# Preparation, layer-2 and tower work moved earlier in the slot schedule of a three-layer CIN kernel, ahead of each slot's scaling and chaining

A Trainium2 kernel in raw Bass, reviewed for correctness before it was run.

## The reference

~~~python
import numpy as np
import jax
import jax.numpy as jnp
def _softmax(x, axis=-1):
    return jax.nn.softmax(x, axis=axis)
def _gelu(x):
    return jax.nn.gelu(x, approximate=True)
def _silu(x):
    return jax.nn.silu(x)
def _sigmoid(x):
    return jax.nn.sigmoid(x)
def _layernorm(x, axis=-1, eps=1e-05):
    m = jnp.mean(x, axis=axis, keepdims=True)
    v = jnp.var(x, axis=axis, keepdims=True)
    return (x - m) / jnp.sqrt(v + eps)
def _scatter_add(tgt, idx, src, axis=0):
    return tgt.at[idx].add(src)
def _segment_sum(src, seg, n):
    return jax.ops.segment_sum(src, seg, n)
kernel_name = 'mk_dlrm_tower_d1_rec_r8_6bf48a'
def setup_inputs(seed: int=0):
    np.random.seed(seed)
    _w = jnp.asarray
    def _rec_inputs():
        import jax
        import jax.numpy as jnp
        _tk = jax.random.key(seed)
        dense_ctx = jax.random.normal(jax.random.fold_in(_tk, 190), (512, 16), jnp.float32)
        ids = jnp.stack([jax.random.randint(jax.random.fold_in(_tk, 200 + f), (512,), 0, v, jnp.int32) for f, v in enumerate([12500, 1000, 125000, 1000, 125000, 12500, 1000, 125000, 12500, 1000, 12500, 125000, 125000, 125000, 1250, 1000, 125000, 1000, 1250, 12500, 125000, 12500, 125000, 125000, 1000, 1000, 125000, 1000, 1250, 125000, 12500, 125000, 12500, 12500, 12500, 125000, 12500, 12500, 1000])], axis=1)
        tbl_0 = 0.05 * jax.random.normal(jax.random.fold_in(_tk, 500 + 0), (12500, 16), jnp.float32)
        tbl_1 = 0.05 * jax.random.normal(jax.random.fold_in(_tk, 500 + 1), (1000, 16), jnp.float32)
        tbl_2 = 0.05 * jax.random.normal(jax.random.fold_in(_tk, 500 + 2), (125000, 16), jnp.float32)
        tbl_3 = 0.05 * jax.random.normal(jax.random.fold_in(_tk, 500 + 3), (1000, 16), jnp.float32)
        tbl_4 = 0.05 * jax.random.normal(jax.random.fold_in(_tk, 500 + 4), (125000, 16), jnp.float32)
        tbl_5 = 0.05 * jax.random.normal(jax.random.fold_in(_tk, 500 + 5), (12500, 16), jnp.float32)
        tbl_6 = 0.05 * jax.random.normal(jax.random.fold_in(_tk, 500 + 6), (1000, 16), jnp.float32)
        tbl_7 = 0.05 * jax.random.normal(jax.random.fold_in(_tk, 500 + 7), (125000, 16), jnp.float32)
        tbl_8 = 0.05 * jax.random.normal(jax.random.fold_in(_tk, 500 + 8), (12500, 16), jnp.float32)
        tbl_9 = 0.05 * jax.random.normal(jax.random.fold_in(_tk, 500 + 9), (1000, 16), jnp.float32)
        tbl_10 = 0.05 * jax.random.normal(jax.random.fold_in(_tk, 500 + 10), (12500, 16), jnp.float32)
        tbl_11 = 0.05 * jax.random.normal(jax.random.fold_in(_tk, 500 + 11), (125000, 16), jnp.float32)
        tbl_12 = 0.05 * jax.random.normal(jax.random.fold_in(_tk, 500 + 12), (125000, 16), jnp.float32)
        tbl_13 = 0.05 * jax.random.normal(jax.random.fold_in(_tk, 500 + 13), (125000, 16), jnp.float32)
        tbl_14 = 0.05 * jax.random.normal(jax.random.fold_in(_tk, 500 + 14), (1250, 16), jnp.float32)
        tbl_15 = 0.05 * jax.random.normal(jax.random.fold_in(_tk, 500 + 15), (1000, 16), jnp.float32)
        tbl_16 = 0.05 * jax.random.normal(jax.random.fold_in(_tk, 500 + 16), (125000, 16), jnp.float32)
        tbl_17 = 0.05 * jax.random.normal(jax.random.fold_in(_tk, 500 + 17), (1000, 16), jnp.float32)
        tbl_18 = 0.05 * jax.random.normal(jax.random.fold_in(_tk, 500 + 18), (1250, 16), jnp.float32)
        tbl_19 = 0.05 * jax.random.normal(jax.random.fold_in(_tk, 500 + 19), (12500, 16), jnp.float32)
        tbl_20 = 0.05 * jax.random.normal(jax.random.fold_in(_tk, 500 + 20), (125000, 16), jnp.float32)
        tbl_21 = 0.05 * jax.random.normal(jax.random.fold_in(_tk, 500 + 21), (12500, 16), jnp.float32)
        tbl_22 = 0.05 * jax.random.normal(jax.random.fold_in(_tk, 500 + 22), (125000, 16), jnp.float32)
        tbl_23 = 0.05 * jax.random.normal(jax.random.fold_in(_tk, 500 + 23), (125000, 16), jnp.float32)
        tbl_24 = 0.05 * jax.random.normal(jax.random.fold_in(_tk, 500 + 24), (1000, 16), jnp.float32)
        tbl_25 = 0.05 * jax.random.normal(jax.random.fold_in(_tk, 500 + 25), (1000, 16), jnp.float32)
        tbl_26 = 0.05 * jax.random.normal(jax.random.fold_in(_tk, 500 + 26), (125000, 16), jnp.float32)
        tbl_27 = 0.05 * jax.random.normal(jax.random.fold_in(_tk, 500 + 27), (1000, 16), jnp.float32)
        tbl_28 = 0.05 * jax.random.normal(jax.random.fold_in(_tk, 500 + 28), (1250, 16), jnp.float32)
        tbl_29 = 0.05 * jax.random.normal(jax.random.fold_in(_tk, 500 + 29), (125000, 16), jnp.float32)
        tbl_30 = 0.05 * jax.random.normal(jax.random.fold_in(_tk, 500 + 30), (12500, 16), jnp.float32)
        tbl_31 = 0.05 * jax.random.normal(jax.random.fold_in(_tk, 500 + 31), (125000, 16), jnp.float32)
        tbl_32 = 0.05 * jax.random.normal(jax.random.fold_in(_tk, 500 + 32), (12500, 16), jnp.float32)
        tbl_33 = 0.05 * jax.random.normal(jax.random.fold_in(_tk, 500 + 33), (12500, 16), jnp.float32)
        tbl_34 = 0.05 * jax.random.normal(jax.random.fold_in(_tk, 500 + 34), (12500, 16), jnp.float32)
        tbl_35 = 0.05 * jax.random.normal(jax.random.fold_in(_tk, 500 + 35), (125000, 16), jnp.float32)
        tbl_36 = 0.05 * jax.random.normal(jax.random.fold_in(_tk, 500 + 36), (12500, 16), jnp.float32)
        tbl_37 = 0.05 * jax.random.normal(jax.random.fold_in(_tk, 500 + 37), (12500, 16), jnp.float32)
        tbl_38 = 0.05 * jax.random.normal(jax.random.fold_in(_tk, 500 + 38), (1000, 16), jnp.float32)
        _rk = jax.random.fold_in(_tk, 7)
        W_top1 = 0.05 * jax.random.normal(jax.random.fold_in(_tk, 801), (400, 512), jnp.float32)
        W_top2 = 0.0441942 * jax.random.normal(jax.random.fold_in(_tk, 802), (512, 256), jnp.float32)
        W_top3 = 0.0625 * jax.random.normal(jax.random.fold_in(_tk, 803), (256, 1), jnp.float32)
        b_top1 = jnp.zeros((512,), jnp.float32)
        b_top2 = jnp.zeros((256,), jnp.float32)
        return (dense_ctx, ids, tbl_0, tbl_1, tbl_2, tbl_3, tbl_4, tbl_5, tbl_6, tbl_7, tbl_8, tbl_9, tbl_10, tbl_11, tbl_12, tbl_13, tbl_14, tbl_15, tbl_16, tbl_17, tbl_18, tbl_19, tbl_20, tbl_21, tbl_22, tbl_23, tbl_24, tbl_25, tbl_26, tbl_27, tbl_28, tbl_29, tbl_30, tbl_31, tbl_32, tbl_33, tbl_34, tbl_35, tbl_36, tbl_37, tbl_38, W_top1, b_top1, W_top2, b_top2, W_top3)
    dense_ctx, ids, tbl_0, tbl_1, tbl_2, tbl_3, tbl_4, tbl_5, tbl_6, tbl_7, tbl_8, tbl_9, tbl_10, tbl_11, tbl_12, tbl_13, tbl_14, tbl_15, tbl_16, tbl_17, tbl_18, tbl_19, tbl_20, tbl_21, tbl_22, tbl_23, tbl_24, tbl_25, tbl_26, tbl_27, tbl_28, tbl_29, tbl_30, tbl_31, tbl_32, tbl_33, tbl_34, tbl_35, tbl_36, tbl_37, tbl_38, W_top1, b_top1, W_top2, b_top2, W_top3 = _rec_inputs()
    def _L0_rec_setup():
        import jax, jax.numpy as jnp
        import numpy as np
        B, F0, D = (512, 39, 16)
        CIN = [128, 128, 128]
        def _cin_layer(X0, Xi, W, b):
            H = W.shape[0]
            F0_, Fi = (X0.shape[1], Xi.shape[1])
            Wr = W.reshape(H, F0_, Fi)
            return jnp.einsum('hjk,bjd,bkd->bhd', Wr, X0, Xi) + b[None, :, None]
        key = jax.random.key(seed)
        ks = jax.random.split(key, 4)
        x = jax.random.normal(ks[0], (B, F0, D), dtype=jnp.float32)
        fields = [F0] + CIN
        inp = {'embedded_features': x}
        for i in range(len(CIN)):
            cin = F0 * fields[i]
            cout = fields[i + 1]
            kw = jax.random.fold_in(ks[1], i)
            inp[f'W{i}'] = jax.random.normal(kw, (cout, cin), dtype=jnp.float32) / np.sqrt(cin)
            inp[f'b{i}'] = jnp.zeros((cout,), dtype=jnp.float32)
        return inp
    _L0_rec_all = _L0_rec_setup()
    _L0_rec_in = {k: v for k, v in _L0_rec_all.items() if k in ('W0', 'b0', 'W1', 'b1', 'W2', 'b2')}
    del _L0_rec_all
    return {'dense_ctx': dense_ctx, 'ids': ids, 'tbl_0': tbl_0, 'tbl_1': tbl_1, 'tbl_2': tbl_2, 'tbl_3': tbl_3, 'tbl_4': tbl_4, 'tbl_5': tbl_5, 'tbl_6': tbl_6, 'tbl_7': tbl_7, 'tbl_8': tbl_8, 'tbl_9': tbl_9, 'tbl_10': tbl_10, 'tbl_11': tbl_11, 'tbl_12': tbl_12, 'tbl_13': tbl_13, 'tbl_14': tbl_14, 'tbl_15': tbl_15, 'tbl_16': tbl_16, 'tbl_17': tbl_17, 'tbl_18': tbl_18, 'tbl_19': tbl_19, 'tbl_20': tbl_20, 'tbl_21': tbl_21, 'tbl_22': tbl_22, 'tbl_23': tbl_23, 'tbl_24': tbl_24, 'tbl_25': tbl_25, 'tbl_26': tbl_26, 'tbl_27': tbl_27, 'tbl_28': tbl_28, 'tbl_29': tbl_29, 'tbl_30': tbl_30, 'tbl_31': tbl_31, 'tbl_32': tbl_32, 'tbl_33': tbl_33, 'tbl_34': tbl_34, 'tbl_35': tbl_35, 'tbl_36': tbl_36, 'tbl_37': tbl_37, 'tbl_38': tbl_38, 'W_top1': W_top1, 'b_top1': b_top1, 'W_top2': W_top2, 'b_top2': b_top2, 'W_top3': W_top3, 'L0_rec_W0': _L0_rec_in['W0'], 'L0_rec_b0': _L0_rec_in['b0'], 'L0_rec_W1': _L0_rec_in['W1'], 'L0_rec_b1': _L0_rec_in['b1'], 'L0_rec_W2': _L0_rec_in['W2'], 'L0_rec_b2': _L0_rec_in['b2']}
def reference(dense_ctx, ids, tbl_0, tbl_1, tbl_2, tbl_3, tbl_4, tbl_5, tbl_6, tbl_7, tbl_8, tbl_9, tbl_10, tbl_11, tbl_12, tbl_13, tbl_14, tbl_15, tbl_16, tbl_17, tbl_18, tbl_19, tbl_20, tbl_21, tbl_22, tbl_23, tbl_24, tbl_25, tbl_26, tbl_27, tbl_28, tbl_29, tbl_30, tbl_31, tbl_32, tbl_33, tbl_34, tbl_35, tbl_36, tbl_37, tbl_38, W_top1, b_top1, W_top2, b_top2, W_top3, L0_rec_W0, L0_rec_b0, L0_rec_W1, L0_rec_b1, L0_rec_W2, L0_rec_b2):
    import jax
    import jax.numpy as jnp
    def _L0_rec_ref(embedded_features, W0, b0, W1, b1, W2, b2):
        import jax, jax.numpy as jnp
        import numpy as np
        B, F0, D = (512, 39, 16)
        CIN = [128, 128, 128]
        def _cin_layer(X0, Xi, W, b):
            H = W.shape[0]
            F0_, Fi = (X0.shape[1], Xi.shape[1])
            Wr = W.reshape(H, F0_, Fi)
            return jnp.einsum('hjk,bjd,bkd->bhd', Wr, X0, Xi) + b[None, :, None]
        X0 = embedded_features
        Ws = [(W0, b0), (W1, b1), (W2, b2)]
        Xi = X0
        res = []
        for W, b in Ws:
            Xi = _cin_layer(X0, Xi, W, b)
            res.append(Xi.sum(axis=2))
        return jnp.concatenate(res, axis=1)
    e = jnp.stack([tbl_0[ids[:, 0]], tbl_1[ids[:, 1]], tbl_2[ids[:, 2]], tbl_3[ids[:, 3]], tbl_4[ids[:, 4]], tbl_5[ids[:, 5]], tbl_6[ids[:, 6]], tbl_7[ids[:, 7]], tbl_8[ids[:, 8]], tbl_9[ids[:, 9]], tbl_10[ids[:, 10]], tbl_11[ids[:, 11]], tbl_12[ids[:, 12]], tbl_13[ids[:, 13]], tbl_14[ids[:, 14]], tbl_15[ids[:, 15]], tbl_16[ids[:, 16]], tbl_17[ids[:, 17]], tbl_18[ids[:, 18]], tbl_19[ids[:, 19]], tbl_20[ids[:, 20]], tbl_21[ids[:, 21]], tbl_22[ids[:, 22]], tbl_23[ids[:, 23]], tbl_24[ids[:, 24]], tbl_25[ids[:, 25]], tbl_26[ids[:, 26]], tbl_27[ids[:, 27]], tbl_28[ids[:, 28]], tbl_29[ids[:, 29]], tbl_30[ids[:, 30]], tbl_31[ids[:, 31]], tbl_32[ids[:, 32]], tbl_33[ids[:, 33]], tbl_34[ids[:, 34]], tbl_35[ids[:, 35]], tbl_36[ids[:, 36]], tbl_37[ids[:, 37]], tbl_38[ids[:, 38]]], axis=1)
    z = _L0_rec_ref(e, L0_rec_W0, L0_rec_b0, L0_rec_W1, L0_rec_b1, L0_rec_W2, L0_rec_b2)
    z = z.reshape(z.shape[0], -1)
    h = jnp.concatenate([z, dense_ctx], axis=1)
    h = jnp.maximum(h @ W_top1 + b_top1, 0.0)
    h = jnp.maximum(h @ W_top2 + b_top2, 0.0)
    y = h @ W_top3
    return y
_drawn_inputs = setup_inputs
def setup_inputs(seed=0):
    import zlib
    import numpy as np
    out = dict(_drawn_inputs(seed))
    spreads = {'b_top1': (0.0, 0.1),
     'b_top2': (0.0, 0.1),
     'L0_rec_b0': (0.0, 0.1),
     'L0_rec_b1': (0.0, 0.1),
     'L0_rec_b2': (0.0, 0.1)}
    factors = {'tbl_0': 8.0,
     'tbl_1': 5.868,
     'tbl_2': 5.364,
     'tbl_3': 6.789,
     'tbl_4': 8.0,
     'tbl_5': 8.0,
     'tbl_6': 8.0,
     'tbl_7': 6.86,
     'tbl_8': 8.0,
     'tbl_9': 8.0,
     'tbl_10': 8.0,
     'tbl_11': 6.856,
     'tbl_12': 8.0,
     'tbl_13': 8.0,
     'tbl_14': 4.286,
     'tbl_15': 5.528,
     'tbl_16': 8.0,
     'tbl_17': 8.0,
     'tbl_18': 8.0,
     'tbl_19': 6.095,
     'tbl_20': 7.27,
     'tbl_21': 8.0,
     'tbl_22': 8.0,
     'tbl_23': 8.0,
     'tbl_24': 8.0,
     'tbl_25': 7.318,
     'tbl_26': 6.029,
     'tbl_27': 8.0,
     'tbl_28': 8.0,
     'tbl_29': 8.0,
     'tbl_30': 6.613,
     'tbl_31': 6.39,
     'tbl_32': 8.0,
     'tbl_33': 6.508,
     'tbl_34': 8.0,
     'tbl_35': 7.584,
     'tbl_36': 8.0,
     'tbl_37': 6.34,
     'tbl_38': 8.0,
     'L0_rec_W0': 3.206}
    for name, (base, spread) in spreads.items():
        noise = np.random.default_rng([zlib.crc32(name.encode()), seed]).standard_normal(out[name].shape)
        drawn = base * np.exp(spread * noise) if base else spread * noise
        out[name] = jnp.asarray(drawn.astype(out[name].dtype))
    for name, factor in factors.items():
        out[name] = (out[name] * factor).astype(out[name].dtype)
    return out
~~~

## The kernel before

This version passed the check below.

~~~python
import concourse.bass as bass
from concourse import mybir
from contextlib import ExitStack
FP32 = mybir.dt.float32
FP32R = mybir.dt.float32r
BF16 = mybir.dt.bfloat16
INT32 = mybir.dt.int32
ALU = mybir.AluOpType
ACT = mybir.ActivationFunctionType
AX = mybir.AxisListType
B, F, D, H, CTX = 512, 39, 16, 128, 16
TOP1, TOP2 = 512, 256
BLOCK_B, MACRO_B, TILE_B = 128, 32, 8
BLOCKS = B // BLOCK_B
MACROS = BLOCK_B // MACRO_B
TILES = MACRO_B // TILE_B
COLS = MACRO_B * D
SHIFTS = (F + 1) // 2
STACK = 3
ROWS = STACK * F
GROUPS = -(-SHIFTS // STACK)
GROUP_ROWS = [F * min(STACK, SHIFTS - STACK * k) for k in range(GROUPS)]
QUADS = 10
S_COLUMNS, S_FACTOR = 3, 5
S_PAIR = [7 + 3 * k for k in range(GROUPS)]
S_ADD = [s + 5 for s in S_PAIR]
S_SPLIT, S_TRANSPOSE = 27, (31, 35)
Q_LAYER2 = 3
S_Z3, S_Z3_STEP, S_H1, S_H2, S_Y = 16, 5, 26, 30, 34
QUAD_J = [list(range(36, 39))] + [list(range(4 * q, 4 * q + 4)) for q in range(9)]
SLOTS = TILES * QUADS
RING = 4
GJ = F + 1
C1 = TOP1 // 128
C2 = TOP2 // 128
W1_PARTS = 3
U_BLOCK = MACROS * SLOTS
TILES_BLOCK = MACROS * TILES
GATHER_BLOCK = 16 * F
CHAIN_TILE = 20
A_TILE = 5
GATHER_TILES = 10
SUM_TILE = 4
def need(engine, sem, value):
    if isinstance(value, int) and value <= 0:
        return
    engine.wait_ge(sem, value)
def build(nc, tables, ids, consts_bf, mask_d, w0_d, w1_d, w2_d, b1_d, cols_d, wt1_d, wt2_d, ctx_d, out):
    with ExitStack() as ctx:
        def sb(name, shape, dt=FP32):
            return ctx.enter_context(nc.sbuf_tensor(name, shape, dt))
        def bank(name):
            return ctx.enter_context(nc.psum_tensor(name, [128, 512], FP32))
        def sem(name):
            return ctx.enter_context(nc.semaphore(name))
        idx = sb("idx", [128, F], INT32)
        emb = sb("emb", [128, F * D])
        rest = sb("rest", [128, D, F])
        parts = sb("parts", [128, D, ROWS], BF16)
        x0s = sb("x0s", [ROWS, BLOCK_B, D], BF16)
        consts = sb("consts", [128, 128 + (GROUPS + 1) * ROWS + F], BF16)
        ident = consts[:, 0:128]
        sel_a_w = consts[0:ROWS, 128:128 + ROWS]
        sel_b_w = [consts[0:ROWS, 128 + (k + 1) * ROWS:128 + (k + 1) * ROWS + GROUP_ROWS[k]]
                   for k in range(GROUPS)]
        sel_i = consts[0:ROWS, 128 + (GROUPS + 1) * ROWS:128 + (GROUPS + 1) * ROWS + F]
        mask = sb("mask", [128, TILE_B])
        w0ab = sb("w0ab", [ROWS, 2, GROUPS, H])
        w0 = sb("w0", [ROWS, GROUPS, H])
        w1h = sb("w1h", [H, F * H], FP32R)
        w1l = sb("w1l", [H, F * H], FP32R)
        w2 = sb("w2", [H, F, H])
        g_all = sb("g_all", [H, GJ, BLOCK_B])
        w1_raw = g_all[:, 0:F, :].rearrange("k j h -> k (j h)")
        b1 = sb("b1", [128, H])
        cols = sb("cols", [128, C1 + 2 * C2 + 2])
        b2d = sb("b2d", [128, 1])
        wt1 = sb("wt1", [128, 3, TOP1])
        wt1c = sb("wt1c", [CTX, TOP1])
        wt2 = sb("wt2", [128, C1, TOP2])
        ctxt = sb("ctxt", [CTX, B])
        fac_a = sb("fac_a", [ROWS, COLS])
        z0 = sb("z0", [ROWS, 2, COLS])
        x1f = sb("x1f", [H, COLS])
        x1h = sb("x1h", [H, 2, COLS], FP32R)
        x1l = sb("x1l", [H, 2, COLS], FP32R)
        x0t = sb("x0t", [128, 2, TILES, GJ])
        bd = sb("bd", [128, TILES, TILE_B, GJ])
        start = sb("start", [128, 2, 3, H])
        prod = sb("prod", [128, 2, 4, 4 * H])
        psum_a = sb("psum_a", [128, 2, 4 * H])
        chain = sb("chain", [128, 2, 4, H])
        total = sb("total", [128, 2, 4 * H])
        half = sb("half", [128, 2 * H])
        x2t = sb("x2t", [128, 2, H])
        z1 = sb("z1", [H, B])
        z2 = sb("z2", [H, BLOCK_B])
        z3 = sb("z3", [H, BLOCK_B])
        h1 = sb("h1", [128, C1, BLOCK_B])
        h2 = sb("h2", [128, C2, BLOCK_B])
        y = sb("y", [1, B])
        bt1 = [cols[:, c:c + 1] for c in range(C1)]
        bt2 = [cols[:, C1 + c:C1 + c + 1] for c in range(C2)]
        wt3 = [cols[:, C1 + C2 + c:C1 + C2 + c + 1] for c in range(C2)]
        b0 = cols[:, C1 + 2 * C2:C1 + 2 * C2 + 1]
        b2 = cols[:, C1 + 2 * C2 + 1:C1 + 2 * C2 + 2]
        p_u = [bank(f"p_u{i}") for i in range(RING)]
        p_sel = bank("p_sel")
        p_x1 = bank("p_x1")
        p_g = bank("p_g")
        p_z = bank("p_z")
        p_tr = p_z[0:ROWS, :].bitcast(BF16)
        idx_in = sem("idx_in")
        consts_in = sem("consts_in")
        mask_in = sem("mask_in")
        w0_in = sem("w0_in")
        w1_in = [sem(f"w1_in{i}") for i in range(W1_PARTS)]
        w2_in = sem("w2_in")
        b1_in = sem("b1_in")
        cols_in = sem("cols_in")
        tower_in = sem("tower_in")
        gathered = sem("gathered")
        ones_set = sem("ones_set")
        w0_summed = sem("w0_summed")
        w1h_made = sem("w1h_made")
        w1l_made = sem("w1l_made")
        b2d_made = sem("b2d_made")
        split_step = sem("split_step")
        tr_full = sem("tr_full")
        x0s_made = sem("x0s_made")
        xt_full = sem("xt_full")
        x0t_made = sem("x0t_made")
        a_full = sem("a_full")
        a_made = sem("a_made")
        b_full = sem("b_full")
        z0_made = sem("z0_made")
        l0_added = sem("l0_added")
        x1f_made = sem("x1f_made")
        x1h_made = sem("x1h_made")
        x1l_made = sem("x1l_made")
        z1_made = sem("z1_made")
        bd_made = sem("bd_made")
        u_full = sem("u_full")
        a_scaled = sem("a_scaled")
        chained = sem("chained")
        summed = sem("summed")
        halved = sem("halved")
        x2_made = sem("x2_made")
        g_full = sem("g_full")
        g_kept = sem("g_kept")
        z3_full = sem("z3_full")
        z3_made = sem("z3_made")
        h1_full = sem("h1_full")
        h1_made = sem("h1_made")
        h2_full = sem("h2_full")
        h2_made = sem("h2_made")
        y_full = sem("y_full")
        y_made = sem("y_made")
        stored = sem("stored")
        block = ctx.enter_context(nc.Block())
        def over_blocks(engine, body):
            body(0, False, True)
            with engine.Fori(1, BLOCKS - 1) as n:
                body(n, True, True)
            body(BLOCKS - 1, True, False)
        @block.sync
        def _(sp):
            sp.dma_start(idx[:], ids[0]).then_inc(idx_in, 16)
            sp.dma_start(consts[:], consts_bf).then_inc(consts_in, 16)
            step = F * H // W1_PARTS
            for i in range(W1_PARTS):
                sp.dma_start(w1_raw[:, i * step:(i + 1) * step], w1_d[:, i * step:(i + 1) * step]).then_inc(w1_in[i], 16)
            sp.dma_start(w0ab[:].rearrange("p a k h -> p (a k h)"), w0_d).then_inc(w0_in, 16)
            sp.dma_start(cols[:], cols_d).then_inc(cols_in, 16)
            sp.dma_start(mask[:], mask_d).then_inc(mask_in, 16)
            sp.dma_start(b1[:], b1_d).then_inc(b1_in, 16)
            sp.dma_start(w2[:].rearrange("k j h -> k (j h)"), w2_d).then_inc(w2_in, 16)
            sp.dma_start(wt1[:], wt1_d[0:3 * 128, :].rearrange("(c p) n -> p c n", p=128)).then_inc(tower_in, 16)
            sp.dma_start(wt1c[:], wt1_d[3 * 128:3 * 128 + CTX, :]).then_inc(tower_in, 16)
            sp.dma_start(wt2[:], wt2_d.rearrange("(c p) n -> p c n", p=128)).then_inc(tower_in, 16)
            sp.dma_start(ctxt[:], ctx_d).then_inc(tower_in, 16)
            with sp.Fori(1, BLOCKS) as n:
                sp.wait_ge(gathered, n * GATHER_BLOCK)
                sp.dma_start(idx[:], ids[n]).then_inc(idx_in, 16)
            sp.wait_ge(y_made, BLOCKS)
            sp.dma_start(out.rearrange("b a -> a b"), y[:]).then_inc(stored, 16)
            sp.wait_ge(stored, 16)
        @block.gpsimd
        def _(pool):
            def gather(f):
                nc.gpsimd.indirect_dma_start(
                    out=emb[:, f * D:(f + 1) * D], out_offset=None, in_=tables[f],
                    in_offset=bass.IndirectOffsetOnAxis(ap=idx[:, 0 + f:f + 1], axis=0)).then_inc(gathered, 16)
            def body(n, has_prev, has_next):
                sent = 0
                for tt in range(TILES_BLOCK):
                    T = n * TILES_BLOCK + tt
                    p = tt % 2
                    if has_next and tt == 0:
                        pool.wait_ge(idx_in, 16 * n + 32)
                        pool.wait_ge(split_step, 4 * n + 4)
                    pool.wait_ge(a_scaled, A_TILE * T + 3)
                    need(pool, summed, SUM_TILE * (T - 1))
                    nc.gpsimd.tensor_tensor(out=psum_a[:, p, :], in0=prod[:, p, 0, :], in1=prod[:, p, 1, :],
                                            op=ALU.add).then_inc(summed, 1)
                    if has_next:
                        upto = min(F, -(-F * (tt + 1) // GATHER_TILES))
                        while sent < upto:
                            gather(sent)
                            sent += 1
                    for i in (2, 3):
                        pool.wait_ge(a_scaled, A_TILE * T + 2 + i)
                        pool.wait_ge(summed, SUM_TILE * T + i - 1)
                        nc.gpsimd.tensor_tensor(out=psum_a[:, p, :], in0=psum_a[:, p, :], in1=prod[:, p, i, :],
                                                op=ALU.add).then_inc(summed, 1)
                    pool.wait_ge(summed, SUM_TILE * T + 3)
                    pool.wait_ge(chained, CHAIN_TILE * (T + 1))
                    need(pool, halved, T - 1)
                    nc.gpsimd.tensor_tensor(out=total[:, p, :], in0=psum_a[:, p, :],
                                            in1=chain[:, p].rearrange("p a h -> p (a h)"),
                                            op=ALU.add).then_inc(summed, 1)
            pool.wait_ge(idx_in, 16)
            for f in range(F):
                gather(f)
            over_blocks(pool, body)
        @block.scalar
        def _(act):
            def evac_tr(n, r):
                need(act, b_full, MACROS * GROUPS * n)
                need(act, xt_full, MACROS * n)
                act.wait_ge(tr_full, 2 * n + r + 1)
                nc.scalar.activation(x0s[:, :, 8 * r:8 * r + 8],
                                     p_tr.rearrange("p (d b) -> p b d", d=8), ACT.Copy).then_inc(x0s_made, 1)
            def evac_x0t(M, par):
                act.wait_ge(xt_full, M + 1)
                need(act, chained, CHAIN_TILE * TILES * (M - 1))
                need(act, a_scaled, A_TILE * TILES * (M - 1))
                need(act, bd_made, TILES * (M - 1))
                nc.scalar.activation(x0t[:, par, :, 0:F],
                                     p_sel[:, 0:TILES * GJ].rearrange("p (t j) -> p t j", j=GJ)[:, :, 0:F],
                                     ACT.Copy).then_inc(x0t_made, 1)
            def evac_a(M):
                act.wait_ge(a_full, M + 1)
                need(act, z0_made, GROUPS * M)
                nc.scalar.activation(fac_a[:], p_sel[0:ROWS, :], ACT.Copy).then_inc(a_made, 1)
            def evac_x1(M, par):
                act.wait_ge(l0_added, GROUPS * (M + 1))
                need(act, z1_made, M)
                need(act, x1l_made, M)
                need(act, x1h_made, M)
                nc.scalar.activation(x1f[:], p_x1[:], ACT.Identity, bias=b0).then_inc(x1f_made, 1)
            def make_x1h(M, par):
                act.wait_ge(x1f_made, M + 1)
                need(act, u_full, SLOTS * (M - 1))
                nc.scalar.activation(x1h[:, par, :], x1f[:], ACT.Copy).then_inc(x1h_made, 1)
            def keep_g(T, tt):
                act.wait_ge(g_full, T + 1)
                nc.scalar.activation(g_all[:, :, TILE_B * tt:TILE_B * (tt + 1)],
                                     p_g[:, 0:TILE_B * GJ].rearrange("h (b j) -> h j b", j=GJ),
                                     ACT.Copy).then_inc(g_kept, 1)
            def scale_quad(T, tt, q):
                p, par, t = tt % 2, (tt // TILES) % 2, tt % TILES
                act.wait_ge(u_full, QUADS * T + q + 1)
                if q == 0:
                    need(act, chained, CHAIN_TILE * (T - 2) + 4)
                    dst = start[:, p].rearrange("p a h -> p (a h)")
                else:
                    need(act, summed, SUM_TILE * (T - 2) + 3)
                    dst = prod[:, p, q // 2 - 1, :]
                u = p_u[(QUADS * tt + q) % RING]
                for i, j in enumerate(QUAD_J[q]):
                    last = nc.scalar.activation(dst[:, i * H:(i + 1) * H], u[:, i * H:(i + 1) * H], ACT.Copy,
                                                scale=x0t[:, par, t, j:j + 1])
                last.then_inc(a_scaled, 1)
            def tower_z(n):
                act.wait_ge(z3_full, n + 1)
                need(act, h1_full, n)
                nc.scalar.activation(z3[:], p_z[:, 0:BLOCK_B], ACT.Identity, bias=b2d[:]).then_inc(z3_made, 1)
                act.wait_ge(g_kept, TILES_BLOCK * (n + 1))
                nc.scalar.activation(z2[:], g_all[:, F, :], ACT.Copy).then_inc(z3_made, 1)
            def tower_h1(n):
                act.wait_ge(h1_full, n + 1)
                need(act, h2_full, n)
                for c in range(C1):
                    nc.scalar.activation(h1[:, c, :], p_z[:, c * BLOCK_B:(c + 1) * BLOCK_B], ACT.Relu,
                                         bias=bt1[c]).then_inc(h1_made, 1)
            def tower_h2(n):
                act.wait_ge(h2_full, n + 1)
                need(act, y_full, n)
                for c in range(C2):
                    nc.scalar.activation(h2[:, c, :], p_z[:, c * BLOCK_B:(c + 1) * BLOCK_B], ACT.Relu,
                                         bias=bt2[c]).then_inc(h2_made, 1)
            def tower_y(n):
                act.wait_ge(y_full, n + 1)
                nc.scalar.activation(y[0:1, bass.ds(BLOCK_B * n, BLOCK_B)], p_z[0:1, 0:BLOCK_B],
                                     ACT.Copy).then_inc(y_made, 1)
            def body(n, has_prev, has_next):
                for m in range(MACROS):
                    M = n * MACROS + m
                    prepares = has_next or m < MACROS - 1
                    act.wait_ge(x0t_made, M + 1)
                    for s in range(SLOTS):
                        tt = m * TILES + s // QUADS
                        q = s % QUADS
                        T = n * TILES_BLOCK + tt
                        if q % 2 == 0:
                            scale_quad(T, tt, q)
                        if has_next and m == MACROS - 2 and s - 1 in S_TRANSPOSE:
                            evac_tr(n + 1, S_TRANSPOSE.index(s - 1))
                        if prepares and s == S_COLUMNS + 1:
                            evac_x0t(M + 1, (m + 1) % 2)
                        if prepares and s == S_FACTOR + 1:
                            evac_a(M + 1)
                        if prepares and s == S_ADD[-1] + 1:
                            evac_x1(M + 1, (m + 1) % 2)
                            make_x1h(M + 1, (m + 1) % 2)
                        if q == Q_LAYER2 + 1 and (has_prev or tt > 1):
                            if tt == 2:
                                need(act, z3_made, 2 * n)
                            keep_g(T - 2, (tt - 2) % TILES_BLOCK)
                        if has_prev and m == 0:
                            if s == S_Z3 + 7:
                                tower_z(n - 1)
                            if s == S_H1 + 1:
                                tower_h1(n - 1)
                            if s == S_H2 + 1:
                                tower_h2(n - 1)
                            if s == S_Y + 1:
                                tower_y(n - 1)
            step = F * H // W1_PARTS
            for i in range(W1_PARTS):
                act.wait_ge(w1_in[i], 16)
                nc.scalar.activation(w1h[:, i * step:(i + 1) * step], w1_raw[:, i * step:(i + 1) * step],
                                     ACT.Copy).then_inc(w1h_made, 1)
            act.wait_ge(cols_in, 16)
            nc.scalar.mul(b2d[:], b2, float(D)).then_inc(b2d_made, 1)
            act.wait_ge(b2d_made, 1)
            act.wait_ge(ones_set, 1)
            evac_tr(0, 0)
            evac_tr(0, 1)
            evac_x0t(0, 0)
            evac_a(0)
            evac_x1(0, 0)
            make_x1h(0, 0)
            act.wait_ge(w1l_made, W1_PARTS)
            over_blocks(act, body)
            n = BLOCKS - 1
            for tt in (TILES_BLOCK - 2, TILES_BLOCK - 1):
                keep_g(TILES_BLOCK * n + tt, tt)
            tower_z(n)
            tower_h1(n)
            tower_h2(n)
            tower_y(n)
        @block.vector
        def _(dve):
            def split_block(n):
                rows = emb[:].rearrange("p (j d) -> p d j", d=D)
                dve.wait_ge(gathered, GATHER_BLOCK * (n + 1))
                need(dve, tr_full, 2 * n)
                nc.vector.tensor_copy(parts[:, :, 0:F], rows).then_inc(split_step, 1)
                dve.wait_ge(split_step, 4 * n + 1)
                nc.vector.tensor_tensor(out=rest[:], in0=rows, in1=parts[:, :, 0:F],
                                        op=ALU.subtract).then_inc(split_step, 1)
                dve.wait_ge(split_step, 4 * n + 2)
                nc.vector.tensor_copy(parts[:, :, F:2 * F], rest[:]).then_inc(split_step, 1)
                dve.wait_ge(split_step, 4 * n + 3)
                nc.vector.tensor_tensor(out=parts[:, :, 2 * F:3 * F], in0=rest[:], in1=parts[:, :, F:2 * F],
                                        op=ALU.subtract).then_inc(split_step, 1)
            def product(M, k):
                rows = GROUP_ROWS[k]
                dve.wait_ge(a_made, M + 1)
                dve.wait_ge(b_full, GROUPS * M + k + 1)
                need(dve, l0_added, GROUPS * M + max(k - 1, 0))
                nc.vector.tensor_tensor(out=z0[0:rows, k % 2, :], in0=p_sel[0:rows, :], in1=fac_a[0:rows, :],
                                        op=ALU.mult).then_inc(z0_made, 1)
            def make_x1l(M, par):
                dve.wait_ge(x1h_made, M + 1)
                need(dve, u_full, SLOTS * (M - 1))
                nc.vector.tensor_tensor(out=x1l[:, par, :], in0=x1f[:], in1=x1h[:, par, :].bitcast(FP32),
                                        op=ALU.subtract).then_inc(x1l_made, 1)
                nc.vector.tensor_reduce(out=z1[:, bass.ds(M * MACRO_B, MACRO_B)],
                                        in_=x1f[:].rearrange("h (b d) -> h b d", d=D),
                                        op=ALU.add, axis=AX.X).then_inc(z1_made, 1)
            def make_bd(T, tt):
                par, t = (tt // TILES) % 2, tt % TILES
                need(dve, g_full, T - 3)
                nc.vector.tensor_tensor(
                    out=bd[:, t], in0=x0t[:, par, t].unsqueeze(1).to_broadcast([128, TILE_B, GJ]),
                    in1=mask[:].unsqueeze(2).to_broadcast([128, TILE_B, GJ]), op=ALU.mult).then_inc(bd_made, 1)
            def chain_quad(T, tt, q):
                p, par, t = tt % 2, (tt // TILES) % 2, tt % TILES
                k = q // 2
                dve.wait_ge(u_full, QUADS * T + q + 1)
                if k == 0:
                    dve.wait_ge(a_scaled, A_TILE * T + 1)
                    need(dve, summed, SUM_TILE * (T - 1))
                u = p_u[(QUADS * tt + q) % RING]
                for i, j in enumerate(QUAD_J[q]):
                    if k == 0:
                        add = b1[:] if i == 0 else start[:, p, i - 1, :]
                    else:
                        add = chain[:, p, i, :]
                        dve.wait_ge(chained, CHAIN_TILE * T + 4 * (k - 1) + i + 1)
                    nc.vector.scalar_tensor_tensor(
                        out=chain[:, p, i, :], in0=u[:, i * H:(i + 1) * H], scalar=x0t[:, par, t, j:j + 1],
                        in1=add, op0=ALU.mult, op1=ALU.add).then_inc(chained, 1)
            def fold_half(T, p):
                dve.wait_ge(summed, SUM_TILE * (T + 1))
                need(dve, x2_made, T)
                nc.vector.tensor_tensor(out=half[:], in0=total[:, p, 0:2 * H], in1=total[:, p, 2 * H:4 * H],
                                        op=ALU.add).then_inc(halved, 1)
            def fold_x2(T, p):
                dve.wait_ge(halved, T + 1)
                need(dve, g_full, T - 1)
                nc.vector.tensor_tensor(out=x2t[:, p, :], in0=half[:, 0:H], in1=half[:, H:2 * H],
                                        op=ALU.add).then_inc(x2_made, 1)
            def body(n, has_prev, has_next):
                for m in range(MACROS):
                    M = n * MACROS + m
                    prepares = has_next or m < MACROS - 1
                    dve.wait_ge(x0t_made, M + 1)
                    for s in range(SLOTS):
                        tt = m * TILES + s // QUADS
                        q = s % QUADS
                        T = n * TILES_BLOCK + tt
                        if q % 2 == 1:
                            chain_quad(T, tt, q)
                        if q == 9:
                            make_bd(T, tt)
                        if q == 5 and (has_prev or tt > 0):
                            fold_half(T - 1, (tt + 1) % 2)
                        if q == 7 and (has_prev or tt > 0):
                            fold_x2(T - 1, (tt + 1) % 2)
                        if has_next and m == MACROS - 2 and s == S_SPLIT:
                            split_block(n + 1)
                        for k in range(GROUPS):
                            if prepares and s == S_PAIR[k] + 1:
                                product(M + 1, k)
                        if prepares and s == S_ADD[-1] + 2:
                            make_x1l(M + 1, (m + 1) % 2)
            nc.vector.memset(x0t[:], 1.0).then_inc(ones_set, 1)
            dve.wait_ge(w0_in, 16)
            nc.vector.tensor_tensor(out=w0[:], in0=w0ab[:, 0], in1=w0ab[:, 1], op=ALU.add).then_inc(w0_summed, 1)
            step = F * H // W1_PARTS
            for i in range(W1_PARTS):
                dve.wait_ge(w1h_made, i + 1)
                nc.vector.tensor_tensor(out=w1l[:, i * step:(i + 1) * step], in0=w1_raw[:, i * step:(i + 1) * step],
                                        in1=w1h[:, i * step:(i + 1) * step].bitcast(FP32),
                                        op=ALU.subtract).then_inc(w1l_made, 1)
            dve.wait_ge(mask_in, 16)
            dve.wait_ge(b1_in, 16)
            split_block(0)
            for k in range(GROUPS):
                product(0, k)
            make_x1l(0, 0)
            over_blocks(dve, body)
            T = TILES_BLOCK * BLOCKS - 1
            fold_half(T, T % 2)
            fold_x2(T, T % 2)
        @block.tensor
        def _(pe):
            def transposes(n, r):
                pe.wait_ge(split_step, 4 * n + 4)
                need(pe, x0s_made, 2 * n + r)
                need(pe, y_made, n - 1)
                for d in range(8):
                    last = nc.tensor.transpose(p_tr[:, 128 * d:128 * (d + 1)], parts[:, 8 * r + d, :], ident)
                last.then_inc(tr_full, 1)
            def columns_on_partitions(n, m, M):
                pe.wait_ge(x0s_made, 2 * n + 2)
                need(pe, z0_made, GROUPS * M)
                for t in range(TILES):
                    b = m * MACRO_B + t * TILE_B
                    last = nc.tensor.matmul(p_sel[:, t * GJ:t * GJ + F],
                                            x0s[:, b:b + TILE_B, :].rearrange("p b d -> p (b d)"), sel_i,
                                            start=True, stop=True)
                last.then_inc(xt_full, 1)
            def x0_cols(m):
                return x0s[:, m * MACRO_B:(m + 1) * MACRO_B, :].rearrange("p b d -> p (b d)")
            def select_a(M, m):
                pe.wait_ge(x0t_made, M + 1)
                nc.tensor.matmul(p_sel[0:ROWS, :], sel_a_w, x0_cols(m), start=True, stop=True).then_inc(a_full, 1)
            def select_b(M, m, k):
                if k == 0:
                    pe.wait_ge(a_made, M + 1)
                else:
                    pe.wait_ge(z0_made, GROUPS * M + k)
                nc.tensor.matmul(p_sel[0:GROUP_ROWS[k], :], sel_b_w[k], x0_cols(m),
                                 start=True, stop=True).then_inc(b_full, 1)
            def add_group(M, k):
                pe.wait_ge(z0_made, GROUPS * M + k + 1)
                if k == 0:
                    need(pe, x1f_made, M)
                nc.tensor.matmul(p_x1[:], w0[0:GROUP_ROWS[k], k, :], z0[0:GROUP_ROWS[k], k % 2, :],
                                 start=(k == 0), stop=(k == GROUPS - 1)).then_inc(l0_added, 1)
            def quad(T, tt, q):
                par, t = (tt // TILES) % 2, tt % TILES
                if q % 2 == 0:
                    need(pe, a_scaled, A_TILE * T + q // 2 - 1)
                else:
                    need(pe, chained, CHAIN_TILE * T + 4 * (q // 2 - 1))
                js = QUAD_J[q]
                u = p_u[(QUADS * tt + q) % RING][:, 0:len(js) * H]
                xh = x1h[:, par, t * 128:(t + 1) * 128]
                xl = x1l[:, par, t * 128:(t + 1) * 128]
                wh = w1h[:, js[0] * H:(js[-1] + 1) * H]
                wl = w1l[:, js[0] * H:(js[-1] + 1) * H]
                nc.tensor.matmul(u, xh, wh, start=True, stop=False)
                nc.tensor.matmul(u, xh, wl, start=False, stop=False)
                nc.tensor.matmul(u, xl, wh, start=False, stop=True).then_inc(u_full, 1)
            def layer2(T, tt):
                t, p = tt % TILES, tt % 2
                pe.wait_ge(x2_made, T + 1)
                pe.wait_ge(bd_made, T + 1)
                need(pe, g_kept, T)
                nc.tensor.matmul(p_g[:, 0:TILE_B * GJ], x2t[:, p, :], bd[:, t].rearrange("p b j -> p (b j)"),
                                 start=True, stop=True).then_inc(g_full, 1)
            def tower_z3(n, j0, j1):
                if j0 == 0:
                    pe.wait_ge(g_kept, TILES_BLOCK * (n + 1))
                    pe.wait_ge(w2_in, 16)
                for j in range(j0, j1):
                    last = nc.tensor.matmul(p_z[:, 0:BLOCK_B], w2[:, j, :], g_all[:, j, :],
                                            start=(j == 0), stop=(j == F - 1))
                if j1 == F:
                    last.then_inc(z3_full, 1)
            def tower_1(n):
                pe.wait_ge(z3_made, 2 * (n + 1))
                pe.wait_ge(tower_in, 64)
                pe.wait_ge(z1_made, MACROS * (n + 1))
                for c in range(C1):
                    o = p_z[:, c * BLOCK_B:(c + 1) * BLOCK_B]
                    w = slice(c * 128, (c + 1) * 128)
                    nc.tensor.matmul(o, wt1[:, 0, w], z1[:, bass.ds(BLOCK_B * n, BLOCK_B)], start=True, stop=False)
                    nc.tensor.matmul(o, wt1[:, 1, w], z2[:], start=False, stop=False)
                    nc.tensor.matmul(o, wt1[:, 2, w], z3[:], start=False, stop=False)
                    last = nc.tensor.matmul(o, wt1c[:, w], ctxt[:, bass.ds(BLOCK_B * n, BLOCK_B)],
                                            start=False, stop=True)
                last.then_inc(h1_full, 1)
            def tower_2(n):
                pe.wait_ge(h1_made, C1 * (n + 1))
                for c in range(C2):
                    for i in range(C1):
                        last = nc.tensor.matmul(p_z[:, c * BLOCK_B:(c + 1) * BLOCK_B], wt2[:, i, c * 128:(c + 1) * 128],
                                                h1[:, i, :], start=(i == 0), stop=(i == C1 - 1))
                last.then_inc(h2_full, 1)
            def tower_3(n):
                pe.wait_ge(h2_made, C2 * (n + 1))
                for i in range(C2):
                    last = nc.tensor.matmul(p_z[0:1, 0:BLOCK_B], wt3[i], h2[:, i, :], start=(i == 0), stop=(i == C2 - 1))
                last.then_inc(y_full, 1)
            def prepare(n, m, M, s):
                if s == S_COLUMNS:
                    columns_on_partitions(n, m, M)
                if s == S_FACTOR:
                    select_a(M, m)
                for k in range(GROUPS):
                    if s == S_ADD[k]:
                        add_group(M, k)
                    if s == S_PAIR[k]:
                        select_b(M, m, k)
            def body(n, has_prev, has_next):
                for m in range(MACROS):
                    M = n * MACROS + m
                    pe.wait_ge(x1h_made, M + 1)
                    pe.wait_ge(x1l_made, M + 1)
                    for s in range(SLOTS):
                        tt = m * TILES + s // QUADS
                        q = s % QUADS
                        T = n * TILES_BLOCK + tt
                        if m < MACROS - 1:
                            prepare(n, m + 1, M + 1, s)
                        elif has_next:
                            prepare(n + 1, 0, M + 1, s)
                        if has_next and m == MACROS - 2 and s in S_TRANSPOSE:
                            transposes(n + 1, S_TRANSPOSE.index(s))
                        if q == Q_LAYER2 and (has_prev or tt > 1):
                            layer2(T - 2, (tt - 2) % TILES_BLOCK)
                        if has_prev and m == 0:
                            if S_Z3 <= s < S_Z3 + 8:
                                tower_z3(n - 1, S_Z3_STEP * (s - S_Z3), min(F, S_Z3_STEP * (s - S_Z3 + 1)))
                            if s == S_H1:
                                tower_1(n - 1)
                            if s == S_H2:
                                tower_2(n - 1)
                            if s == S_Y:
                                tower_3(n - 1)
                        quad(T, tt, q)
            pe.wait_ge(consts_in, 16)
            pe.wait_ge(w0_summed, 1)
            transposes(0, 0)
            transposes(0, 1)
            columns_on_partitions(0, 0, 0)
            select_a(0, 0)
            for k in range(GROUPS):
                select_b(0, 0, k)
                add_group(0, k)
            pe.wait_ge(w1l_made, W1_PARTS)
            over_blocks(pe, body)
            n = BLOCKS - 1
            T = TILES_BLOCK * BLOCKS - 1
            for tt in (TILES_BLOCK - 2, TILES_BLOCK - 1):
                layer2(TILES_BLOCK * n + tt, tt)
            tower_z3(n, 0, F)
            tower_1(n)
            tower_2(n)
            tower_3(n)
def _stacked_selectors(np):
    picks = []
    for k in range(-1, GROUPS):
        m = np.zeros((128, ROWS), np.float32)
        for r in range(ROWS):
            shift = 0 if k < 0 else STACK * k + r // F
            m[np.arange(STACK) * F + (r % F + shift) % F, r] = 1
        picks.append(m)
    plain = np.zeros((128, F), np.float32)
    for j in range(F):
        plain[np.arange(STACK) * F + j, j] = 1
    return np.concatenate([np.eye(128, dtype=np.float32), *picks, plain], axis=1)
def kernel(**inputs):
    import ml_dtypes
    import numpy as np
    import concourse.bacc as bacc
    from concourse.bass_utils import run_bass_kernel_spmd
    x = {k: np.asarray(v) for k, v in inputs.items()}
    f32 = np.float32
    shift = np.arange(SHIFTS)[:, None]
    j = np.arange(F)[None, :]
    k = (j + shift) % F
    w0 = x["L0_rec_W0"].reshape(H, F, F)
    w0ab = np.zeros((STACK * GROUPS, F, 2, H), f32)
    w0ab[:SHIFTS, :, 0] = w0[:, j + 0 * shift, k].transpose(1, 2, 0)
    w0ab[1:SHIFTS, :, 1] = w0[:, k[1:], (j + 0 * shift)[1:]].transpose(1, 2, 0)
    w0ab = w0ab.reshape(GROUPS, ROWS, 2, H).transpose(1, 2, 0, 3).reshape(ROWS, 2 * GROUPS * H)
    w_j = {n: x[f"L0_rec_W{n}"].reshape(H, F, H).transpose(2, 1, 0).reshape(H, F * H) for n in (1, 2)}
    cols = np.concatenate([x["b_top1"].reshape(C1, 128).T, x["b_top2"].reshape(C2, 128).T,
                           x["W_top3"].reshape(C2, 128).T, x["L0_rec_b0"][:, None], x["L0_rec_b2"][:, None]], axis=1)
    arrays = {
        "ids": x["ids"].reshape(BLOCKS, BLOCK_B, F),
        "consts": _stacked_selectors(np).astype(ml_dtypes.bfloat16),
        "mask": (np.arange(128)[:, None] // D == np.arange(TILE_B)[None, :]).astype(f32),
        "w0ab": w0ab, "w1": w_j[1], "w2": w_j[2],
        "b1": np.broadcast_to(x["L0_rec_b1"], (128, H)),
        "cols": cols, "wt1": x["W_top1"], "wt2": x["W_top2"], "ctx": x["dense_ctx"].T,
    }
    arrays = {k + "_in": np.ascontiguousarray(v) for k, v in arrays.items()}
    tables = {f"tbl_{f}": np.ascontiguousarray(x[f"tbl_{f}"]) for f in range(F)}
    nc = bacc.Bacc("TRN2", target_bir_lowering=False, num_devices=1)
    def declare(name, a):
        return nc.dram_tensor(name, a.shape, mybir.dt.from_np(a.dtype), kind="ExternalInput").ap()
    table_aps = [declare(name, a) for name, a in tables.items()]
    args = [declare(name, a) for name, a in arrays.items()]
    out = nc.dram_tensor("out", (B, 1), FP32, kind="ExternalOutput").ap()
    build(nc, table_aps, *args, out)
    result = run_bass_kernel_spmd(nc, [{**tables, **arrays}], core_ids=[0])
    return result.results[0]["out"]
~~~

## The change

The change shortens the round trips between the tensor engine and the two engines that drain its PSUM banks. The scalar and vector engines now take up evacuations, products and tower steps in the slot in which the tensor engine issues them, before that slot's own `scale_quad` or `chain_quad`. The column transposition and factor selection for the next macro start at slots 1 and 4, and the tower stages move one slot earlier to fit. The arithmetic and every semaphore count stay as they were.

~~~diff
--- before.py
+++ after.py
@@ -20,14 +20,14 @@
 ROWS = STACK * F
 GROUPS = -(-SHIFTS // STACK)
 GROUP_ROWS = [F * min(STACK, SHIFTS - STACK * k) for k in range(GROUPS)]
 QUADS = 10
-S_COLUMNS, S_FACTOR = 3, 5
+S_COLUMNS, S_FACTOR = 1, 4
 S_PAIR = [7 + 3 * k for k in range(GROUPS)]
 S_ADD = [s + 5 for s in S_PAIR]
 S_SPLIT, S_TRANSPOSE = 27, (31, 35)
 Q_LAYER2 = 3
-S_Z3, S_Z3_STEP, S_H1, S_H2, S_Y = 16, 5, 26, 30, 34
+S_Z3, S_Z3_STEP, S_H1, S_H2, S_Y = 15, 5, 25, 29, 33
 QUAD_J = [list(range(36, 39))] + [list(range(4 * q, 4 * q + 4)) for q in range(9)]
 SLOTS = TILES * QUADS
 RING = 4
 GJ = F + 1
@@ -302,32 +302,32 @@
                     for s in range(SLOTS):
                         tt = m * TILES + s // QUADS
                         q = s % QUADS
                         T = n * TILES_BLOCK + tt
-                        if q % 2 == 0:
-                            scale_quad(T, tt, q)
-                        if has_next and m == MACROS - 2 and s - 1 in S_TRANSPOSE:
-                            evac_tr(n + 1, S_TRANSPOSE.index(s - 1))
-                        if prepares and s == S_COLUMNS + 1:
+                        if has_next and m == MACROS - 2 and s in S_TRANSPOSE:
+                            evac_tr(n + 1, S_TRANSPOSE.index(s))
+                        if prepares and s == S_COLUMNS:
                             evac_x0t(M + 1, (m + 1) % 2)
-                        if prepares and s == S_FACTOR + 1:
+                        if prepares and s == S_FACTOR:
                             evac_a(M + 1)
-                        if prepares and s == S_ADD[-1] + 1:
+                        if prepares and s == S_ADD[-1]:
                             evac_x1(M + 1, (m + 1) % 2)
                             make_x1h(M + 1, (m + 1) % 2)
-                        if q == Q_LAYER2 + 1 and (has_prev or tt > 1):
+                        if q == Q_LAYER2 and (has_prev or tt > 1):
                             if tt == 2:
                                 need(act, z3_made, 2 * n)
                             keep_g(T - 2, (tt - 2) % TILES_BLOCK)
                         if has_prev and m == 0:
                             if s == S_Z3 + 7:
                                 tower_z(n - 1)
-                            if s == S_H1 + 1:
+                            if s == S_H1:
                                 tower_h1(n - 1)
-                            if s == S_H2 + 1:
+                            if s == S_H2:
                                 tower_h2(n - 1)
-                            if s == S_Y + 1:
+                            if s == S_Y:
                                 tower_y(n - 1)
+                        if q % 2 == 0:
+                            scale_quad(T, tt, q)
             step = F * H // W1_PARTS
             for i in range(W1_PARTS):
                 act.wait_ge(w1_in[i], 16)
                 nc.scalar.activation(w1h[:, i * step:(i + 1) * step], w1_raw[:, i * step:(i + 1) * step],
@@ -422,10 +422,8 @@
                     for s in range(SLOTS):
                         tt = m * TILES + s // QUADS
                         q = s % QUADS
                         T = n * TILES_BLOCK + tt
-                        if q % 2 == 1:
-                            chain_quad(T, tt, q)
                         if q == 9:
                             make_bd(T, tt)
                         if q == 5 and (has_prev or tt > 0):
                             fold_half(T - 1, (tt + 1) % 2)
@@ -433,12 +431,14 @@
                             fold_x2(T - 1, (tt + 1) % 2)
                         if has_next and m == MACROS - 2 and s == S_SPLIT:
                             split_block(n + 1)
                         for k in range(GROUPS):
-                            if prepares and s == S_PAIR[k] + 1:
+                            if prepares and s == S_PAIR[k]:
                                 product(M + 1, k)
-                        if prepares and s == S_ADD[-1] + 2:
+                        if prepares and s == S_ADD[-1] + 1:
                             make_x1l(M + 1, (m + 1) % 2)
+                        if q % 2 == 1:
+                            chain_quad(T, tt, q)
             nc.vector.memset(x0t[:], 1.0).then_inc(ones_set, 1)
             dve.wait_ge(w0_in, 16)
             nc.vector.tensor_tensor(out=w0[:], in0=w0ab[:, 0], in1=w0ab[:, 1], op=ALU.add).then_inc(w0_summed, 1)
             step = F * H // W1_PARTS
~~~

## The check

The check is the build for the chip, then a run in the instruction-level simulator with its race detector on. The run must end, and the outputs must be finite and agree with the reference within bounds. The ways it can end:

A. it passes
B. a data race: two accesses to the same memory (SBUF, PSUM or DRAM) that nothing orders, a PSUM bank conflict among them
C. a semaphore race: a wait that different increments can meet, or an increment or clear that is not ordered with a wait and can change what the wait sees
D. deadlock or hang: instructions wait on each other for ever, whether the build finds the cycle, the simulator stops, or the run times out
E. NaN or inf turns up in an output or on the way
F. wrong values: finite, but they differ from the reference by more than the check allows
G. a read of memory that was never written or still holds another tile's data, or an access out of bounds
H. the build refuses the kernel: no space, an operand or instruction that the hardware rules do not allow, or a check of the builder such as low-precision accumulation
I. the chip stops the program with an error

## The review, before the run

Only program order changes; no wait value or operand does. The main risk is therefore a wait cycle, followed by an ordering that the old positions supplied without a semaphore. M' = M+1 is the macro being prepared.

**Same-slot rule.** In slot s the PE issues preparation, transposes, `layer2` and tower work before `quad`. `quad` at s needs only the scale or chain of slot s-4, through `A_TILE * T + q // 2 - 1` or `CHAIN_TILE * T + 4 * (q // 2 - 1)`. ACT or DVE may therefore wait on PE work of its own slot, provided that PE work depends only on earlier ACT and DVE slots.

**Preparation chain.**
- PE 1 `columns_on_partitions` waits for `z0_made` 7·M', last raised at DVE slot 25 of the previous macro.
- ACT 1 `evac_x0t` waits for `xt_full` from PE 1. It also waits for `chained` 80·M and `bd_made` 4·M, both complete at DVE slot 39 of macro M-1. No DVE work up to there needs ACT slot 1 of macro M.
- PE 4 `select_a` needs ACT 1, and ACT 4 `evac_a` needs PE 4. PE 7 `select_b` needs ACT 4, and DVE 7 `product` needs PE 7.
- `product(k)` at 7+3k needs `add_group(k-2)` at PE 6+3k. `select_b(k)` needs the product three slots earlier.
- The last `add_group` is at PE 30. `evac_x1` and `make_x1h` are at ACT 30, and `make_x1l` at DVE 31. The next macro's PE start waits for both.

**Transposes.** `split_block` is at DVE 27. Its gathers are all issued by Pool tile 9, which needs no scales or chains later than tile 9. PE 31 is followed by ACT 31, then PE 35 and ACT 35. The next block's `columns_on_partitions` at slot 1 of m=3 waits for `x0s_made`. The overwrite of `x0s` is held by `b_full` 28·(n+1), reached at slot 25.

**Least trusted place: the tower beside `keep_g`.** At tt=2 ACT waits for its own `z3_made` 2n before overwriting `g_all`. `keep_g` now falls at slot 23. With the old `S_Z3` of 16, `tower_z` would also be at 23 but after it in program order, and ACT would wait on itself. `S_Z3 = 15` puts `tower_z` at 22, so the wait is met. PE begins `tower_z3` at 15 and needs `g_kept` 16n, raised by `keep_g` at ACT 13. The later stages run PE 25/ACT 25, PE 29/ACT 29 and PE 33/ACT 33, each PE stage following the earlier ACT stage. At slot 33 both engines do layer 2 before the last tower step.

**Folds and Pool.** `fold_half(T-1)` at q=5 waits for Pool's total. That total needs `chained` 20·T and the scale at slot 8 of T-1, both in the previous tile. `layer2(T-2)` needs `fold_x2(T-2)` at q=7 of tile T-1.

**Reuse and races.**
- `x0t`: the write is held by `chained`, `a_scaled` and `bd_made`, one per reader.
- `p_sel`: each new matmul is held by `z0_made`, `x0t_made` or `a_made`, which also prevents a bank conflict.
- `z0`, `fac_a`, `x1f`, `x1h` and `x1l` keep explicit holds from their readers.
- `p_x1` is held by `x1f_made` and `p_g` by `g_kept`. `p_z` passes through `z3_made`, `h1_made`, `h2_made`, `y_made` and `x0s_made`.
- `p_u`: 160 slots per block is a multiple of 4, so the ring index continues correctly across blocks.
- `bd`, `x2t`, `prod`, `start` and `chain` keep waits that do not depend on slot position.

**Trips.** Block 0 skips the nonpositive waits through `need`. Blocks 1 and 2 run in `Fori`, and block 3 prepares nothing at m=3. The tails are unchanged. Semaphores have the same single producers, apart from the unchanged DMA counters.

**Build and numerics.** There are no new shapes, allocations or dtypes. The accumulation order of every sum is the same.

Chances: A 93%, B 2%, C 1%, D 2%, E 0%, F 1%, G 0%, H 1%, I 0%.

Forecast: A

## The result

The version passed the check.

## An earlier try

An earlier version of this change deadlocked:

~~~text
DeadlockException: Deadlock detected!
simulate(): machine quiescent with 5 timeline(s) still parked — deadlock:
  core 0 I-10806: parked on SemWait { wait: SyncWait { sync_type: semaphore, id: 111, ant_name: Some("gathered"), wait_mode: sem_ge_reg, wait_value: None, wait_reg: Some("SP_tmp_71") }, receive_overhead_ns: 0 }
  core 0 I-2148: parked on SemWait { wait: SyncWait { sync_type: semaphore, id: 141, ant_name: Some("z3_made"), wait_mode: sem_ge_reg, wait_value: None, wait_reg: Some("Activation_tmp_2145") }, receive_overhead_ns: 4 }
  core 0 I-4930: parked on SemWait { wait: SyncWait { sync_type: semaphore, id: 132, ant_name: Some("u_full"), wait_mode: sem_ge_reg, wait_value: None, wait_reg: Some("DVE_tmp_4926") }, receive_overhead_ns: 11 }
  core 0 I-641: parked on SemWait { wait: SyncWait { sync_type: semaphore, id: 133, ant_name: Some("a_scaled"), wait_mode: sem_ge_reg, wait_value: None, wait_reg: Some("Pool_tmp_638") }, receive_overhead_ns: 8 }
  core 0 I-8680: parked on SemWait { wait: SyncWait { sync_type: semaphore, id: 141, ant_name: Some("z3_made"), wait_mode: sem_ge_reg, wait_value: None, wait_reg: Some("PE_tmp_8416") }, receive_overhead_ns: 12 }
[cut]
~~~

From that version to this one:

~~~diff
--- before.py
+++ after.py
@@ -26,7 +26,7 @@
 S_ADD = [s + 5 for s in S_PAIR]
 S_SPLIT, S_TRANSPOSE = 27, (31, 35)
 Q_LAYER2 = 3
-S_Z3, S_Z3_STEP, S_H1, S_H2, S_Y = 16, 5, 26, 30, 34
+S_Z3, S_Z3_STEP, S_H1, S_H2, S_Y = 15, 5, 25, 29, 33
 QUAD_J = [list(range(36, 39))] + [list(range(4 * q, 4 * q + 4)) for q in range(9)]
 SLOTS = TILES * QUADS
 RING = 4
~~~

## Which parts matter

Each of these was run through the same check:

- the change without its part at lines 24 to 24 (from `S_COLUMNS, S_FACTOR = 3, 5`) of the kernel before: passed the check
- the change without its part at lines 29 to 29 (from `S_Z3, S_Z3_STEP, S_H1, S_H2, S_Y = 16, 5, 26, 30, 34`) of the kernel before: deadlocked ("DeadlockException: Deadlock detected! / simulate(): machine quiescent with 5 timeline(s) still parked — deadlock: /   core 0 I-10806: parked on SemWait { wait: SyncWait { sync_type: semaphore, id: 111, ant_name: Some("gathered"), wait_mode: sem_ge_reg, wait_value: None, wait_reg: Some("SP_tmp_71") }, receive_overhead_ns: 0 }")
- the change without its part at lines 306 to 317 (from `if q % 2 == 0:`) of the kernel before: failed with a data race ("RaceCondition: Single-core race (core 0) / WRITE(start) without proper synchronization with prior op WRITE(start) which is Activation instruction #11, but this WRITE is only synchronized with Activation instructions through #10. / Prior Instruction I-1428 : ACT Activation wait:S[u_full]>=1 out=[dt.float32@start_set:[[768, 128], [1, 128]]] in=[dt.float32@p_u0_set:[[512, 128], [1, 128]], 0, dt.float32@x0t_set+36:[[320, 128], [1, 1]], 0] func=ActivationFunctionType.Copy ")

## Why

The change moves ACT evacuations and DVE products to the slot in which the PE issues their counterpart (`make_x1l` to the slot after), and puts the other work of each slot ahead of that slot's `scale_quad` or `chain_quad`. No wait value changed, so the first question is whether some engine now waits for something that comes later in its own stream or in a ring of streams.

**The place that decides: `keep_g` beside `tower_z` on ACT.** In a body with a previous block, at m=0, ACT runs `need(act, z3_made, 2 * n)` when tt is 2, and then `keep_g`. This protects `g_all`, which the layer-3 matmuls and the z2 copy of the previous block still read. Only `tower_z(n - 1)`, on ACT itself, raises `z3_made` to 2n.

- Before the change `keep_g` sat at q=4, slot 24, and `tower_z` at `S_Z3 + 7`, slot 23. The holder came first.
- The change moves `keep_g` to q=3, slot 23. `tower_z` was already in the PE's own slot, so its condition did not move with the others.
- With `S_Z3` at 16 both fall in slot 23, and the `keep_g` branch stands above the tower branch. ACT then waits for an increment that lies later in its own stream.
- With `S_Z3` at 15 `tower_z` falls in slot 22, and the wait at 23 is met.

The earlier try and the run without the part at line 29 are the same code, and both deadlocked. In the earlier try's message ACT is parked on `z3_made`, and this is ACT's only wait on that semaphore. PE is parked on it too; its only such wait is in `tower_1`, at slot 26 there, beyond ACT's stop. DVE on `u_full`, Pool on `a_scaled` and SP on `gathered` fit as followers. Block 0 skips the wait because its value is 0, so block 1 is the first that can stop.

**The tower after that.** PE starts `tower_z3` at slot 15 and waits for `g_kept` at 16n; ACT reaches that count with `keep_g` at slot 13. The last eighth is PE slot 22, and ACT drains it in slot 22. The pairs at 25, 29 and 33 run in the same order on both engines. At 33 `layer2` precedes `tower_3`, and `keep_g` precedes `tower_y`.

**The same-slot waits.** In each slot the PE issues preparation before `quad`, and `quad` needs the scale or chain of four slots earlier. An evacuation in slot s may therefore wait for the PE's slot s, provided that this PE work needs only earlier ACT and DVE slots. Examples are `evac_x0t` at 1, `evac_a` at 4, `product` at 7+3k and `evac_x1` at 30. The run with `S_COLUMNS, S_FACTOR = 3, 5` also passed, so that move is neither needed for the pass nor harmful to it here.

**Buffers.** Reuse is held by semaphores that do not depend on the slot: `z0_made`, `x0t_made` and `a_made` for `p_sel`, `x1f_made` for `p_x1`, and `g_kept` for `p_g`.

**The race in the run without lines 306 to 317.** That run keeps the old `scale_quad` at the top of the slot and also has the new one at the bottom. ACT's setup has ten compute instructions before the loop, so instruction #11 is the first scale of block 0. The second copy writes `start` again, and no wait between the two orders it after the first. This is a doubled call; it says nothing against the new order.

**Not settled.** Line 29 was reverted as a whole, so the runs do not separate `S_Z3` from `S_H1`, `S_H2` and `S_Y`; the code points to `S_Z3`. The DVE reordering was not left out in any run. Putting `tower_z` above `keep_g` with `S_Z3` at 16 was not run.

## On a chip

The pass says nothing about whether the new order is faster, and no timing is shown. The split into `x1h` and `x1l` also relies on how FP32R values are rounded on the chip, about which nothing is shown.

## The review in hindsight

The forecast was right. The step that decided it was "With the old `S_Z3` of 16, `tower_z` would also be at 23 but after it in program order, and ACT would wait on itself." It came from placing both ACT calls in slot numbers and then comparing their order in the text. The earlier try deadlocked with ACT parked on `z3_made`, as that sentence predicts; the run without line 29 is the same code and deadlocked too.

The same-slot rule was also worked out from the waits of `quad`, which reach back four slots, rather than assumed, and the passing run with `S_COLUMNS, S_FACTOR = 3, 5` does not contradict it. No real flaw is visible in the steps the runs bear on.

## What to carry to other kernels

When work in a statically scheduled kernel moves by a slot, list every wait that an engine makes on a semaphore it raises itself, and place waiter and raiser by slot and then by code order within the slot. A step whose condition did not move with its neighbours deserves the first look: here a gap of one slot vanished and the engine waited for its own later instruction. When code is moved rather than copied, check that the old call is gone, since one version with both calls failed as a write-write race.
